# A change to a kernel

A Trainium2 kernel in Tile for eight cores. Each change is traced through the code before it is run; then its result is given, and at the end why.

## The inputs

From the reference program:

~~~python
kernel_name = 'mk_recurrent_d1_jaxref_r8_d90832'
~~~

The reference program's inputs, by name, type and shape, before any split over the cores:

~~~text
L0_attn_hidden_states: bfloat16 [8, 512, 128]
L0_attn_Wq: bfloat16 [128, 128]
L0_attn_bq: bfloat16 [128]
L0_attn_Wk: bfloat16 [128, 128]
L0_attn_bk: bfloat16 [128]
L0_attn_Wv: bfloat16 [128, 128]
L0_attn_bv: bfloat16 [128]
L0_attn_Wo: bfloat16 [384, 128]
L0_attn_bo: bfloat16 [128]
L0_attn_Wg: bfloat16 [128, 3]
L0_attn_bg: bfloat16 [3]
L0_attn_Wc: bfloat16 [512, 128]
L0_attn_bc: bfloat16 [128]
L0_attn_Ws: bfloat16 [128, 1]
L0_attn_bs: bfloat16 [1]
L0_ffn_Wq: bfloat16 [1024, 128]
L0_ffn_keys: bfloat16 [8, 32, 2, 64]
L0_ffn_W_down: bfloat16 [8192, 128]
L0_ffn_W_up: bfloat16 [8192, 128]
~~~

## The kernel

This version passes the check below.

~~~python
import numpy as np
import concourse.bass as bass
import concourse.tile as tile
from concourse import mybir
from concourse.kernels.custom_comms.mesh import tile_mesh_allgather_device
F = mybir.dt.float32
B = mybir.dt.bfloat16
H = mybir.dt.float16
A = mybir.AluOpType
AF = mybir.ActivationFunctionType
X = mybir.AxisListType.X
SCALE = float(1.0 / np.sqrt(8.0))
PAD = -60000.0
NE = 57
E0, A0, B0, V0, U0, NR = 32, 41, 57, 73, 89, 105
def input_shard_spec():
    return {"L0_attn_hidden_states": (("core_a", "core_b", "hbm"), None, None)}
def candidates():
    rows = [(2, 2), (2, 3), (2, 4), None, None, None, (4, 2), (3, 2), (3, 3)]
    rows += [(0, j) for j in range(16)]
    rows += [(i, 0) for i in range(1, 16)] + [None]
    rows += [(1, j) for j in range(1, 8)] + [None] * 3 + [(i, 1) for i in range(7, 1, -1)]
    assert len(rows) == NE
    return rows
def constants():
    idn = np.eye(128, dtype=np.float16)
    tri = (np.arange(128)[:, None] < np.arange(128)[None, :]).astype(np.float16)
    iota = np.broadcast_to(np.arange(64, dtype=np.float16), (128, 64))
    sel = np.zeros((256, NE), np.float16)
    for e, ij in enumerate(candidates()):
        if ij is not None:
            sel[ij[0] * 16 + ij[1], e] = 1.0
    sel = sel.reshape(2, 128, NE).transpose(1, 0, 2).reshape(128, 2 * NE)
    return np.concatenate([idn, tri, iota, sel], axis=1)
def window_mask():
    w = np.arange(4)[:, None]
    q = np.arange(128)[None, :]
    k = np.arange(80)[None, :]
    ind = (q // 32 == w).astype(np.float32)
    msk = np.where((k >= 16 * w) & (k < 16 * w + 32), 0.0, -1.0e30).astype(np.float32)
    return np.concatenate([ind, msk], axis=1)
def kernel(tc, ins, outs):
    nc = tc.nc
    out = outs[0]
    x = ins["L0_attn_hidden_states"]
    g = lambda n: ins["L0_attn_" + n]
    wdn, wup, wqf, keys = (ins["L0_ffn_" + n] for n in ("W_down", "W_up", "Wq", "keys"))
    ctab = constants()
    NCST = ctab.shape[1]
    cst = nc.inline_tensor(ctab, name="cst")
    wmk = nc.inline_tensor(window_mask(), name="wmk")
    mm = nc.tensor.matmul
    act = nc.scalar.activation
    vtt = nc.vector.tensor_tensor
    with tc.tile_pool(name="sb", bufs=1) as sb, tc.tile_pool(
        name="ps", bufs=8, space=bass.MemoryType.PSUM
    ) as psp:
        def T(name, shape, dt):
            return sb.tile(shape, dt, name=name)
        def bank(name, shape, dt=F):
            return psp.tile(shape, dt, name=name, tag="bank")
        nc.scalar.preload_act_table_set("natural_log_exp_and_others")
        xs = T("xs", [128, 4, 128], B)
        nc.sync.dma_start(
            out=xs[:].rearrange("p (a b) d -> p a (b d)", a=2),
            in_=x[0].rearrange("(a p b) d -> p a (b d)", a=2, b=2),
        )
        cs = T("cs", [128, NCST], H)
        nc.sync.dma_start(out=cs[:], in_=cst[:, :])
        keyn = T("keyn", [128, 2, 128], B)
        nc.sync.dma_start(
            out=keyn[:], in_=keys[:, :, :, :].rearrange("(a h) k p d -> (h k) a (p d)", a=2)
        )
        wqr = T("wqr", [128, 8, 128], B)
        wq_v = wqf[:, :].rearrange("(p h d) k -> p d h k", p=2, h=8)
        for p in range(2):
            nc.sync.dma_start(out=wqr[64 * p : 64 * p + 64], in_=wq_v[p])
        wa = T("wa", [128, 3, 128], B)
        for i, n in enumerate(("Wq", "Wk", "Wv")):
            nc.sync.dma_start(out=wa[:, i, :], in_=g(n)[:, :])
        wdr = T("wdr", [128, 2, 128], B)
        nc.sync.dma_start(out=wdr[:], in_=wdn[0:256, :].rearrange("(c r) d -> r c d", c=2))
        wur = T("wur", [128, 2, 128], B)
        nc.sync.dma_start(out=wur[:], in_=wup[0:256, :].rearrange("(c r) d -> r c d", c=2))
        wo = T("wo", [128, 3, 128], B)
        nc.sync.dma_start(out=wo[:], in_=g("Wo")[:, :].rearrange("(c d) k -> d c k", c=3))
        wc = T("wc", [128, 4, 128], B)
        nc.sync.dma_start(out=wc[:], in_=g("Wc")[:, :].rearrange("(c d) k -> d c k", c=4))
        wm = T("wm", [4, 208], F)
        nc.sync.dma_start(out=wm[:], in_=wmk[:, :])
        epsc = T("epsc", [128, 1], F)
        nc.vector.memset(epsc[:], 1e-5)
        ones = T("ones", [128, 128], H)
        nc.vector.memset(ones[:], 1.0)
        half = T("half", [128, 4], F)
        nc.vector.memset(half[:], -0.5)
        ws2 = T("ws2", [128, 2], B)
        nc.gpsimd.dma_start(out=ws2[:, 0:1], in_=g("Ws")[:, :])
        bcol = T("bcol", [128, 3], B)
        for i, n in enumerate(("bq", "bc", "bv")):
            nc.gpsimd.dma_start(out=bcol[:, i : i + 1], in_=g(n)[:].rearrange("(d o) -> d o", o=1))
        wg = T("wg", [128, 3], B)
        nc.gpsimd.dma_start(out=wg[:], in_=g("Wg")[:, :])
        brow = T("brow", [1, 132], B)
        nc.gpsimd.dma_start(out=brow[:, 128:131], in_=g("bg")[:].rearrange("(o d) -> o d", o=1))
        nc.gpsimd.dma_start(out=brow[:, 0:128], in_=g("bo")[:].rearrange("(o d) -> o d", o=1))
        idh, trih, ioh = cs[:, 0:128], cs[:, 128:256], cs[:, 256:320]
        selm = lambda c: cs[:, 320 + NE * c : 320 + NE * (c + 1)]
        st = T("st", [128, 4, 6], F)
        mv = T("mv", [128, 4, 2], F)
        lv = T("lv", [128, 4], F)
        rstd = T("rstd", [128, 4], F)
        xnh = T("xnh", [128, 4, 128], H)
        xth = T("xth", [128, 512], H)
        def ln_half(a):
            for c in (2 * a, 2 * a + 1):
                nc.vector.bn_stats(st[:, c, :], xs[:, c, :])
            for c in (2 * a, 2 * a + 1):
                nc.vector.bn_aggr(mv[:, c, :], st[:, c, :])
            s2 = slice(2 * a, 2 * a + 2)
            act(lv[:, s2], mv[:, s2, 1], AF.Ln, bias=epsc[:])
            act(rstd[:, s2], lv[:, s2], AF.Exp, scale=-0.5)
            for c in (2 * a, 2 * a + 1):
                nc.vector.tensor_scalar(
                    xnh[:, c, :], xs[:, c, :], mv[:, c, 0:1], rstd[:, c : c + 1], A.subtract, A.mult
                )
            xt_ps = bank(f"xt_ps{a}", [128, 2, 128])
            for b in range(2):
                mm(xt_ps[:, b, :], xnh[:, 2 * a + b, :], idh, start=True, stop=True)
            nc.scalar.copy(
                xth[:, 256 * a : 256 * a + 256].rearrange("d (p b) -> d b p", b=2), xt_ps[:]
            )
        def xtile(c):
            a, b = c // 2, c % 2
            return xth[:, 256 * a : 256 * a + 256].rearrange("d (p b) -> d b p", b=2)[:, b, :]
        ln_half(0)
        kt_ps = bank("kt_ps", [128, 256])
        for a in range(2):
            mm(kt_ps[:, 128 * a : 128 * a + 128], keyn[:, a, :], idh, start=True, stop=True)
        kt = T("kt", [128, 256], B)
        nc.scalar.copy(kt[:], kt_ps[:])
        mh = T("mh", [128, 32, 2, 8], H)
        for p in range(2):
            m_ps = bank(f"m_ps{p}", [128, 8, 32])
            for h in range(8):
                mm(
                    m_ps[:, h, :],
                    wqr[64 * p : 64 * p + 64, h, :],
                    kt[64 * p : 64 * p + 64, 32 * h : 32 * h + 32],
                    start=True,
                    stop=True,
                )
            nc.scalar.copy(mh[:, :, p, :].rearrange("q k h -> q h k"), m_ps[:])
        xab = []
        S_t = []
        for hf in range(2):
            xa = T(f"xa{hf}", [128, 32, 2, 2, 8], H)
            xb = T(f"xb{hf}", [128, 32, 2, 2, 8], H)
            xab.append((xa, xb))
            S = T(f"S{hf}", [128, NR, 16], H)
            S_t.append(S)
        def sims_half(hf):
            xa = xab[hf][0]
            for cc in range(2):
                c = 2 * hf + cc
                s_ps = bank(f"s_ps{c}", [128, 32, 2, 8])
                mm(
                    s_ps[:].rearrange("q k p h -> q (k p h)"),
                    xtile(c),
                    mh[:].rearrange("q k p h -> q (k p h)"),
                    start=True,
                    stop=True,
                )
                nc.scalar.copy(xa[:, :, :, cc, :], s_ps[:])
        sims_half(0)
        ln_half(1)
        sims_half(1)
        for S in S_t:
            for lo, n in ((35, 3), (72, 1), (80, 3)):
                nc.gpsimd.memset(S[:, lo : lo + n, :], PAD)
        def mirror(src, dst, n):
            v = src.rearrange("q (b n) l -> q b n l", n=n)
            w = dst.rearrange("q (b n) l -> q b n l", n=n)
            m = n // 2
            a0, a1 = v[:, :, 0:m, :], v[:, :, m:n, :][:, :, ::-1, :]
            vtt(w[:, :, 0:m, :], a0, a1, A.max)
            vtt(w[:, :, m:n, :][:, :, ::-1, :], a0, a1, A.min)
        def clean(src, dst, n):
            v = src.rearrange("q (b n) l -> q b n l", n=n)
            w = dst.rearrange("q (b n) l -> q b n l", n=n)
            m = n // 2
            vtt(w[:, :, 0:m, :], v[:, :, 0:m, :], v[:, :, m:n, :], A.max)
            vtt(w[:, :, m:n, :], v[:, :, 0:m, :], v[:, :, m:n, :], A.min)
        def sort_half(hf):
            cur, nxt = (t[:].rearrange("q k p c h -> q k (p c h)") for t in xab[hf])
            for n in (2, 4, 8, 16):
                mirror(cur, nxt, n)
                cur, nxt = nxt, cur
                k = n // 2
                while k > 1:
                    clean(cur, nxt, k)
                    cur, nxt = nxt, cur
                    k //= 2
            vtt(nxt[:, 0:16], cur[:, 0:16], cur[:, 16:32][:, ::-1, :], A.max)
            cur, nxt = nxt, cur
            for n in (16, 8, 4, 2):
                clean(cur[:, 0:16], nxt[:, 0:16], n)
                cur, nxt = nxt, cur
            return cur[:, 0:16]
        def cand_half(hf, srt, eng):
            S = S_t[hf]
            tt = eng.tensor_tensor
            sx, sy = srt[:, :, 0:16], srt[:, :, 16:32]
            def bc(ap, n):
                return ap.to_broadcast([128, n, 16])
            zy = lambda j, n=1: S[:, A0 + j : A0 + j + n]
            zx = lambda i, n=1: S[:, B0 - 1 + i : B0 - 1 + i + n]
            tt(S[:, A0 : A0 + 16], sy, bc(sy[:, 0:1], 16), A.subtract)
            tt(S[:, B0 : B0 + 15], sx[:, 1:16], bc(sx[:, 0:1], 15), A.subtract)
            tt(S[:, V0 : V0 + 7], zy(1, 7), bc(zx(1), 7), A.add)
            tt(S[:, V0 + 10 : V0 + 16], zx(2, 6)[:, ::-1], bc(zy(1), 6), A.add)
            tt(S[:, E0 : E0 + 3], zy(2, 3), bc(zx(2), 3), A.add)
            tt(S[:, E0 + 6 : E0 + 8], zx(3, 2)[:, ::-1], bc(zy(2), 2), A.add)
            tt(S[:, E0 + 8 : E0 + 9], zx(3), zy(3), A.add)
        def weights_half(hf):
            S = S_t[hf]
            ex = T(f"ex{hf}", [128, NE, 16], H)
            act(ex[:], S[:, E0 : E0 + NE], AF.Exp)
            W1 = T(f"W1{hf}", [128, 40, 16], H)
            W2 = T(f"W2{hf}", [128, 40, 16], H)
            K = T(f"K{hf}", [128, 48, 16], H)
            vtt(S[:, U0 : U0 + 16], S[:, A0 : A0 + 16], S[:, B0 : B0 + 16][:, ::-1], A.max)
            clean(S[:, V0 : V0 + 32], S[:, 0:32], 16)
            clean(S[:, 0:40], W1[:], 8)
            clean(W1[:], W2[:], 4)
            clean(W2[:], W1[:], 2)
            vtt(K[:, 0:16], W1[:, 0:16], W1[:, 16:32][:, ::-1], A.max)
            vtt(K[:, 16:24], K[:, 0:8], K[:, 8:16], A.min)
            clean(K[:, 16:24], K[:, 24:32], 8)
            clean(K[:, 24:32], K[:, 16:24], 4)
            clean(K[:, 16:24], K[:, 24:32], 2)
            nc.gpsimd.tensor_copy(K[:, 37:38], S[:, E0 + 8 : E0 + 9])
            vtt(K[:, 32:37], K[:, 26:31], W1[:, 32:37][:, ::-1], A.min)
            vtt(K[:, 38:42], K[:, 31:35], K[:, 34:38], A.max)
            vtt(K[:, 42:44], K[:, 38:40], K[:, 40:42], A.max)
            vtt(K[:, 44:45], K[:, 42:43], K[:, 43:44], A.max)
            mk = T(f"mk{hf}", [128, NE, 16], H)
            vtt(mk[:], S[:, E0 : E0 + NE], K[:, 44:45].to_broadcast([128, NE, 16]), A.is_ge)
            w = T(f"w{hf}", [128, NE, 16], H)
            vtt(w[:], ex[:], mk[:], A.mult)
            den = T(f"den{hf}", [128, 16], F)
            nc.vector.tensor_reduce(den[:], w[:].rearrange("q e l -> q l e"), axis=X, op=A.add)
            rd = T(f"rd{hf}", [128, 1, 16], H)
            with nc.allow_low_precision("softmax weights are held in fp16"):
                nc.vector.reciprocal(rd[:, 0, :], den[:])
            wn = T(f"wn{hf}", [128, NE, 2, 8], H)
            vtt(wn[:].rearrange("q e c h -> q e (c h)"), w[:], rd[:].to_broadcast([128, NE, 16]), A.mult)
            return wn
        idf = T("idf", [128, 128], F)
        nc.gpsimd.tensor_copy(idf[:], idh)
        nc.gpsimd.memset(ws2[:, 1:2], 1.0)
        wmb = T("wmb", [4, 208], B)
        nc.gpsimd.tensor_copy(wmb[:], wm[:])
        bcf = T("bcf", [128, 1], F)
        nc.gpsimd.tensor_copy(bcf[:], bcol[:, 1:2])
        srt0 = sort_half(0)
        cand_half(0, srt0, nc.gpsimd)
        wdu_ps = bank("wdu_ps", [128, 256])
        for c in range(2):
            mm(wdu_ps[:, 0:NE], wdr[:, c, :], selm(c), start=(c == 0), stop=(c == 1))
        for c in range(2):
            mm(wdu_ps[0:NE, 128:256], selm(c), wur[:, c, :], start=(c == 0), stop=(c == 1))
        wdt = T("wdt", [128, NE], B)
        nc.scalar.copy(wdt[:], wdu_ps[:, 0:NE])
        wu = T("wu", [NE, 128], B)
        nc.scalar.copy(wu[:], wdu_ps[0:NE, 128:256])
        ht_ps = bank("ht_ps", [NE, 512])
        mm(ht_ps[:], wdt[:], xth[:], start=True, stop=True)
        gt = T("gt", [NE, 512], F)
        act(gt[:], ht_ps[:], AF.Gelu)
        g_ps = bank("g_ps", [128, 4, 3])
        for c in range(4):
            mm(g_ps[:, c, :], ones[0:1, :], brow[:, 128:131], start=True, stop=False)
            mm(g_ps[:, c, :], xth[:, 128 * c : 128 * c + 128], wg[:], start=False, stop=True)
        gs = T("gs", [128, 4, 3], F)
        act(gs[:], g_ps[:], AF.Tanh, scale=0.5)
        sm = T("sm", [128, 10], F)
        nc.gpsimd.memset(sm[:], 1.0)
        nc.gpsimd.tensor_scalar(gs[:], gs[:], 0.5, 0.5, A.mult, A.add)
        gsum = T("gsum", [128, 4], F)
        nc.gpsimd.tensor_tensor(gsum[:], gs[:, :, 0], gs[:, :, 1], A.add)
        nc.gpsimd.tensor_tensor(gsum[:], gsum[:], gs[:, :, 2], A.add)
        nc.gpsimd.tensor_scalar(sm[:, 6:10], gsum[:], 1e-6, None, A.add)
        xr_ps = bank("xr_ps", [128, 4, 128])
        for c in range(4):
            mm(xr_ps[:, c, :], xs[:, c, :], idh, start=True, stop=True)
        xrt = T("xrt", [128, 4, 128], B)
        nc.scalar.copy(xrt[:], xr_ps[:])
        u_ps = bank("u_ps", [128, 8])
        for c in range(4):
            mm(u_ps[:, c : c + 1], xrt[:, c, :], ws2[:, 0:1], start=True, stop=True)
        mm(u_ps[:, 4:5], ones[:], ws2[:, 0:1], start=True, stop=True)
        ncol = T("ncol", [128, 6], F)
        nc.vector.tensor_copy(ncol[:, 4:5], u_ps[:, 4:5])
        nc.vector.scalar_tensor_tensor(
            ncol[:, 0:4], mv[:, :, 0], ncol[:, 4:5], u_ps[:, 0:4], A.mult, A.subtract
        )
        nc.gpsimd.tensor_tensor(ncol[:, 0:4], ncol[:, 0:4], rstd[:], A.mult)
        sc_ps = bank("sc_ps", [128, 512])
        for c in range(4):
            mm(
                sc_ps[:, 128 * c : 128 * c + 128],
                ncol[:, c : c + 1].to_broadcast([128, 128]),
                idf[:],
                start=True,
                stop=True,
            )
        lg = T("lg", [128, 4], F)
        junk = T("junk", [128, 512], H)
        for c in range(4):
            act(junk[:], sc_ps[:], AF.Sign, bias=ncol[:, c : c + 1], scale=-1.0, accum_out=lg[:, c : c + 1])
        mt = T("mt", [128, 2, 2], H)
        mtf = T("mtf", [128, 4], F)
        nc.vector.tensor_scalar(mt[:].rearrange("p a b -> p (a b)"), lg[:], -384.0, None, A.is_le)
        nc.vector.tensor_scalar(mtf[:], lg[:], -384.0, None, A.is_le)
        pos_ps = bank("pos_ps", [128, 2, 2])
        kw = dict(skip_group_check=True)
        mm(pos_ps[:], trih, mt[:, :, 0:1].to_broadcast([128, 2, 2]), start=True, stop=False, **kw)
        mm(pos_ps[:], trih, mt[:, :, 1:2].to_broadcast([128, 2, 2]), start=False, stop=False, **kw)
        for b in range(2):
            mm(pos_ps[:, 1, :], ones[:], mt[:, 0, b : b + 1].to_broadcast([128, 2]), start=False, stop=False, **kw)
        mm(pos_ps[:, :, 1], idh, mt[:, :, 0], start=False, stop=True, **kw)
        pos = T("pos", [128, 4], F)
        nc.vector.tensor_copy(pos[:], pos_ps[:].rearrange("p a b -> p (a b)"))
        sel = T("sel", [128, 4, 64], H)
        for c in range(4):
            nc.vector.tensor_scalar(
                sel[:, c, :], ioh, pos[:, c : c + 1], mtf[:, c : c + 1], A.is_equal, A.mult
            )
        wt_ps = bank("wt_ps", [128, 3, 128])
        for i in range(3):
            mm(wt_ps[:, i, :], wa[:, i, :], idh, start=True, stop=True)
        wt = T("wt", [128, 3, 128], B)
        nc.scalar.copy(wt[:], wt_ps[:])
        av_ps = bank("av_ps", [128, 512])
        wo_f = wo[:].rearrange("d c k -> d (c k)")
        mm(av_ps[:, 0:128], wt[:, 0, :], wt[:, 1, :], start=True, stop=True)
        mm(av_ps[:, 128:512], wt[:, 2, :], wo_f, start=True, stop=True)
        av = T("av", [128, 512], H)
        nc.scalar.copy(av[:], av_ps[:])
        qa = av[:, 0:128]
        vo_w = lambda i: av[:, 128 + 128 * i : 256 + 128 * i]
        cb_ps = bank("cb_ps", [128, 512])
        mm(cb_ps[:, 384:385], wt[:, 1, :], bcol[:, 0:1], start=True, stop=True)
        mm(cb_ps[0:1, 0:384], bcol[:, 2:3], wo_f, start=True, stop=True)
        cq = T("cq", [128, 1], F)
        nc.scalar.copy(cq[:], cb_ps[:, 384:385])
        bvo = T("bvo", [1, 384], H)
        nc.scalar.copy(bvo[:], cb_ps[0:1, 0:384])
        xc_ps = bank("xc_ps", [128, 512])
        for c in range(4):
            mm(xc_ps[:, 128:192], xnh[:, c, :], sel[:, c, :], start=(c == 0), stop=(c == 3))
        for r in range(4):
            mm(
                xc_ps[:, 0:128],
                wc[:, r, :],
                xth[:].rearrange("d (n r) -> d r n", r=4)[:, r, :],
                start=(r == 0),
                stop=(r == 3),
            )
        xc = T("xc", [128, 192], H)
        act(xc[:, 0:128], xc_ps[:, 0:128], AF.Identity, bias=bcf[:])
        nc.scalar.copy(xc[:, 128:192], xc_ps[:, 128:192])
        q_ps = bank("q_ps", [128, 512])
        mm(q_ps[:, 0:272], qa, xth[:, 0:272], start=True, stop=True)
        mm(q_ps[:, 272:464], qa, xc[:], start=True, stop=True)
        qw = T("qw", [128, 16, 32], H)
        act(qw[:, :, 0:16], q_ps[:, 0:256].rearrange("d (w i) -> d w i", i=16), AF.Identity, bias=cq[:])
        act(qw[:, :, 16:32], q_ps[:, 16:272].rearrange("d (w i) -> d w i", i=16), AF.Identity, bias=cq[:])
        qc = T("qc", [128, 192], H)
        act(qc[:], q_ps[:, 272:464], AF.Identity, bias=cq[:])
        vw_ps = bank("vw_ps", [80, 4, 128])
        for i in range(4):
            mm(vw_ps[:, i, :], ones[0:1, 0:80], bvo[:, 256:384], start=True, stop=False)
            mm(vw_ps[:, i, :], xth[:, 64 * i : 64 * i + 80], vo_w(2), start=False, stop=True)
        vw = T("vw", [80, 4, 128], H)
        nc.scalar.copy(vw[:], vw_ps[:])
        vc_ps = bank("vc_ps", [128, 2, 128])
        for i, (lo, n) in enumerate(((0, 128), (128, 64))):
            mm(vc_ps[0:n, i, :], ones[0:1, 0:n], bvo[:, 128 * i : 128 * i + 128], start=True, stop=False)
            mm(vc_ps[0:n, i, :], xc[:, lo : lo + n], vo_w(i), start=False, stop=True)
        vc = T("vc", [128, 2, 128], H)
        nc.scalar.copy(vc[:, 0, :], vc_ps[:, 0, :])
        nc.scalar.copy(vc[0:64, 1, :], vc_ps[0:64, 1, :])
        a_ps = bank("a_ps", [128, 512])
        for i in range(4):
            o = a_ps[:, 80 * i : 80 * i + 80]
            mm(o, wmb[:, 0:128], wmb[:, 128:208], start=True, stop=False)
            mm(
                o,
                qw[:, 4 * i : 4 * i + 4, :].rearrange("d w i -> d (w i)"),
                xth[:, 64 * i : 64 * i + 80],
                start=False,
                stop=True,
            )
        mm(a_ps[:, 320:448], qc[:, 0:128], xc[:, 0:128], start=True, stop=True)
        mm(a_ps[0:64, 448:512], qc[:, 128:192], xc[:, 128:192], start=True, stop=True)
        mx = T("mx", [128, 6], F)
        nc.gpsimd.memset(mx[:], 0.0)
        nc.vector.reduce_max(mx[:, 0:4], a_ps[:, 0:320].rearrange("q (g k) -> q g k", g=4), axis=X)
        nc.vector.reduce_max(mx[:, 4:5], a_ps[:, 320:448], axis=X)
        nc.vector.reduce_max(mx[0:64, 5:6], a_ps[0:64, 448:512], axis=X)
        nmx = T("nmx", [128, 6], F)
        nc.gpsimd.tensor_scalar(nmx[:], mx[:], -SCALE, None, A.mult)
        pr = T("pr", [128, 512], H)
        cuts = [(80 * i, 80, 128) for i in range(4)] + [(320, 128, 128), (448, 64, 64)]
        for i, (lo, n, rows) in enumerate(cuts):
            act(
                pr[0:rows, lo : lo + n],
                a_ps[0:rows, lo : lo + n],
                AF.Exp,
                bias=nmx[0:rows, i : i + 1],
                scale=SCALE,
                accum_out=sm[0:rows, i : i + 1],
            )
        rc = T("rc", [128, 10], F)
        nc.vector.reciprocal(rc[:], sm[:])
        fac = T("fac", [128, 6], F)
        ptt = nc.gpsimd.tensor_tensor
        ptt(fac[:, 0:4], rc[:, 0:4], rc[:, 6:10], A.mult)
        ptt(fac[:, 0:4], fac[:, 0:4], gs[:, :, 2], A.mult)
        ptt(fac[:, 4:6], rc[:, 4:6], gs[:, 0, 0:2], A.mult)
        ptt(fac[:, 4:6], fac[:, 4:6], rc[:, 6:7].to_broadcast([128, 2]), A.mult)
        pg = T("pg", [128, 512], H)
        for i, (lo, n, rows) in enumerate(cuts):
            nc.vector.tensor_scalar(
                pg[0:rows, lo : lo + n], pr[0:rows, lo : lo + n], fac[0:rows, i : i + 1], None, A.mult
            )
        pt_ps = bank("pt_ps", [128, 704], H)
        for i in range(4):
            nc.tensor.transpose(pt_ps[0:80, 128 * i : 128 * i + 128], pg[:, 80 * i : 80 * i + 80], idh)
        nc.tensor.transpose(pt_ps[:, 512:640], pg[:, 320:448], idh)
        nc.tensor.transpose(pt_ps[0:64, 640:704], pg[0:64, 448:512], idh[0:64, 0:64])
        pt = T("pt", [128, 704], H)
        nc.scalar.copy(pt[0:80, 0:512], pt_ps[0:80, 0:512])
        nc.scalar.copy(pt[:, 512:640], pt_ps[:, 512:640])
        nc.scalar.copy(pt[0:64, 640:704], pt_ps[0:64, 640:704])
        y_ps = bank("y_ps", [128, 4, 128])
        for c in range(4):
            a, b = c // 2, c % 2
            o = y_ps[:, c, :]
            mm(o, ones[0:1, :], brow[:, 0:128], start=True, stop=False, **kw)
            mm(o, xtile(c), idh, start=False, stop=False, **kw)
            even = lambda lo, n, rows: pt[0:rows, lo : lo + n].rearrange("k (p b) -> k b p", b=2)[:, b, :]
            if a == 0:
                mm(y_ps[0:64, c, :], even(512, 128, 128), vc[:, 0, :], start=False, stop=False, **kw)
                mm(y_ps[0:32, c, :], even(640, 64, 64), vc[0:64, 1, :], start=False, stop=False, **kw)
            for s in range(2):
                gi = 2 * a + s
                mm(
                    y_ps[64 * s : 64 * s + 64, c, :], even(128 * gi, 128, 80), vw[:, gi, :],
                    start=False, stop=(s == 1), **kw,
                )
        st2 = T("st2", [128, 4, 6], F)
        mv2 = T("mv2", [128, 4, 2], F)
        rs2 = T("rs2", [128, 4], F)
        for c in range(4):
            nc.vector.bn_stats(st2[:, c, :], y_ps[:, c, :])
            nc.vector.bn_aggr(mv2[:, c, :], st2[:, c, :])
        nc.gpsimd.tensor_scalar(rs2[:], mv2[:, :, 1], 4e-6, None, A.add)
        nc.gpsimd.tensor_tensor(rs2[:], rs2[:], half[:], A.pow)
        nc.gpsimd.tensor_scalar(rs2[:], rs2[:], 0.5, None, A.mult)
        nb2 = T("nb2", [128, 4], F)
        nc.gpsimd.tensor_tensor(nb2[:], mv2[:, :, 0], rs2[:], A.mult)
        nc.gpsimd.tensor_scalar(nb2[:], nb2[:], -1.0, None, A.mult)
        sh = T("sh", [128, 4, 128], H)
        for c in range(4):
            act(sh[:, c, :], y_ps[:, c, :], AF.Identity, bias=nb2[:, c : c + 1], scale=rs2[:, c : c + 1])
        srt1 = sort_half(1)
        cand_half(1, srt1, nc.vector)
        def final_half(hf, wn):
            res = T(f"res{hf}", [128, 2, 128], B)
            wt_acc = bank(f"wt_acc{hf}", [NE, 2, 128])
            for cc in range(2):
                for h in range(8):
                    mm(wt_acc[:, cc, :], wn[:, :, cc, h], idh, start=(h == 0), stop=(h == 7))
            at = T(f"at{hf}", [NE, 2, 128], H)
            vtt(
                at[:], wt_acc[:],
                gt[:, 256 * hf : 256 * hf + 256].rearrange("e (p b) -> e b p", b=2), A.mult,
            )
            f_ps = bank(f"f_ps{hf}", [128, 2, 128])
            for cc in range(2):
                mm(f_ps[:, cc, :], at[:, cc, :], wu[:], start=True, stop=True)
            th = T(f"th{hf}", [128, 2, 128], H)
            act(th[:], f_ps[:], AF.Tanh, scale=0.5)
            u = T(f"u{hf}", [128, 2, 128], H)
            nc.vector.scalar_tensor_tensor(u[:], th[:], 1.0, f_ps[:], A.add, A.mult)
            sl = slice(2 * hf, 2 * hf + 2)
            v = T(f"v{hf}", [128, 2, 128], H)
            vtt(v[:], u[:], sh[:, sl, :], A.mult)
            vtt(res[:], v[:], xs[:, sl, :], A.add)
            every = T(f"every{hf}", [128, 8, 256], B)
            tile_mesh_allgather_device(
                tc, every[:], res[:].rearrange("p c d -> p (c d)"), "R p f -> S p R f",
                replica_groups=[list(range(8))],
            )
            nc.sync.dma_start(
                out=out[:, 256 * hf : 256 * hf + 256, :].rearrange("r (p b) d -> p r (b d)", b=2),
                in_=every[:],
            )
        wn0 = weights_half(0)
        final_half(0, wn0)
        wn1 = weights_half(1)
        final_half(1, wn1)
~~~

## The check

Each version is built for the chip and then run in the instruction-level simulator with its race detector on. The run must end, and the outputs must be finite and agree with the reference within bounds. A version can fail by a data race, a semaphore race, a deadlock, NaN or inf, wrong values, a read of memory that it has not written, or a refusal by the build. The simulator fills memory that was never written with NaN and refuses most reads of bytes that still belong to an earlier tile. Tile gives a tile its slot at its first write; tiles of one tag take their slots in the order in which the code first writes them, while other ready work may be reordered; a deadlock over slots is found when the kernel is built. The race detector takes semaphore waits and drains, with what follows from them, as order. Queue order serves between TensorE's matmuls and transposes, except in the row-tile case below; on another engine it does not order a compute instruction's write after an earlier compute instruction's read, whatever the distance. It also counts as data races, when nothing orders them, two engines on one PSUM bank and 32-partition quadrant, reads included; two matmuls from different row tiles of one tiling mode into one bank and quadrant; and two Pool instructions in which different Q7 cores both read or both write the same 16 partitions, the cores being counted from each operand's start partition. A wait on an engine's compute instruction covers its earlier compute instructions. Most reads of SBUF or PSUM bytes last written under another tensor's name are refused, padding included.

## Change 1, to the kernel above

~~~diff
--- before.py
+++ after.py
@@ -2,7 +2,11 @@
 import concourse.bass as bass
 import concourse.tile as tile
 from concourse import mybir
-from concourse.kernels.custom_comms.mesh import tile_mesh_allgather_device
+from concourse.libnrt import (
+    PhysicalAddress,
+    get_dma_mask_from_physical,
+    logical_to_physical_core_id,
+)
 F = mybir.dt.float32
 B = mybir.dt.bfloat16
 H = mybir.dt.float16
@@ -500,16 +504,44 @@
             v = T(f"v{hf}", [128, 2, 128], H)
             vtt(v[:], u[:], sh[:, sl, :], A.mult)
             vtt(res[:], v[:], xs[:, sl, :], A.add)
-            every = T(f"every{hf}", [128, 8, 256], B)
-            tile_mesh_allgather_device(
-                tc, every[:], res[:].rearrange("p c d -> p (c d)"), "R p f -> S p R f",
-                replica_groups=[list(range(8))],
-            )
-            nc.sync.dma_start(
-                out=out[:, 256 * hf : 256 * hf + 256, :].rearrange("r (p b) d -> p r (b d)", b=2),
-                in_=every[:],
-            )
-        wn0 = weights_half(0)
-        final_half(0, wn0)
-        wn1 = weights_half(1)
-        final_half(1, wn1)
+            return res
+        every = [T(f"every{hf}", [128, 8, 256], B) for hf in range(2)]
+        def send_half(cc, hf, res):
+            sem = cc.sems[hf]
+            for arm in tc.SwitchCoreId([mybir.EngineType.Pool, mybir.EngineType.SP], n=128):
+                rank = arm.logical % 8
+                first = arm.logical - rank
+                dst = logical_to_physical_core_id(first, arm.node_id_4, trn_type="TRN2")
+                pa = PhysicalAddress.from_phys(dst, node_id=arm.node_id_4)
+                mask = get_dma_mask_from_physical(int(arm) % 128, dst)
+                cc.remote_dma(
+                    every[hf][:, rank, :],
+                    res[:].rearrange("p c d -> p (c d)"),
+                    remote_sem=sem,
+                    dma_engine_mask=mask,
+                    pid=pa.pnc,
+                    routing_id=pa.rid,
+                )
+                if rank == 0:
+                    total = sum(
+                        bin(
+                            get_dma_mask_from_physical(
+                                logical_to_physical_core_id(first + r, arm.node_id_4, trn_type="TRN2"), dst
+                            )
+                        ).count("1")
+                        for r in range(8)
+                    )
+                    cc.wait_inc(sem, total, acquire=[every[hf][:]])
+                    nc.sync.dma_start(
+                        out=out[:, 256 * hf : 256 * hf + 256, :].rearrange("r (p b) d -> p r (b d)", b=2),
+                        in_=every[hf][:],
+                    )
+        with tc.collective(
+            replica_groups=[list(range(8))], shared_outs=[e[:] for e in every], sems=2
+        ) as cc:
+            wn0 = weights_half(0)
+            res0 = final_half(0, wn0)
+            send_half(cc, 0, res0)
+            wn1 = weights_half(1)
+            res1 = final_half(1, wn1)
+            send_half(cc, 1, res1)
~~~

### Trace

1. Hunks in order.
- Hunk 1 swaps the `tile_mesh_allgather_device` import for `PhysicalAddress`, `get_dma_mask_from_physical` and `logical_to_physical_core_id`.
- Hunk 2 makes `final_half` end at `return res`, so its `every{hf}` tile, its allgather and its output DMA go.
- It creates `every0` and `every1`, [128, 8, 256] bf16, outside `final_half`, under the same names.
- It adds `send_half`: a per-core switch over Pool and SP, one `cc.remote_dma` per core to the group's first core, and on rank 0 a `cc.wait_inc` and the output DMA.
- It puts both halves of weights, final and send inside one `tc.collective` with two semaphores.
- No PSUM bank, pool tag or compute instruction is altered.

2. Values sent. `res` is [128, 2, 128] bf16, filled by `vtt(res[:], v[:], xs[:, sl, :], A.add)` on VectorE. `res[:].rearrange("p c d -> p (c d)")` is [128, 256]. The destination `every[hf][:, rank, :]` is also [128, 256] bf16. There is no cast and the element counts agree. The new DMA reads `res`, a tracked tile, so the read waits for the VectorE write. `res0` and `res1` carry separate names in a bufs=1 pool, so half 1 does not overwrite the source of half 0.

3. Core arithmetic. With logical ids 0 to 7: logical 0 gives rank 0, first 0; logical 3 gives rank 3, first 0; logical 7 gives rank 7, first 0. With a later arm, logical 13, rank is 5 and first is 8. Every core of a group therefore addresses the same core `first`. Slots 0 to 7 of `every[hf]` are filled by distinct ranks, rank 0's own share included, because the `remote_dma` call stands outside `if rank == 0`. No slot stays unwritten on rank 0, and no two senders overlap.

4. Does a peer's `every` address match rank 0's? The program is one for all cores, with `every` allocated once, before the switch, and listed in `shared_outs=[e[:] for e in every]`. The arms differ in what they send, not in what they allocate. The address of slot `rank` is therefore the same expression on each core. How the collective gives these tiles their slots is inside `tc.collective`, which is not printed.

5. Semaphore for half 0. `sem = cc.sems[0]`; each core sends once with `remote_sem=sem` and a mask from `get_dma_mask_from_physical(int(arm) % 128, dst)`. Rank 0 waits for `total`, the sum over r = 0..7 of the set bits of the mask from core `first + r` to `dst`. The sender's mask uses `int(arm) % 128` as source, while the sum uses `logical_to_physical_core_id(first + r, ...)`. These agree if `int(arm)` is the physical id, as the pairing with `arm.logical` suggests. If each engine in the mask posts one increment, the count is exact. The Trainium skill says that each participating engine's last descriptor is a strongly ordered +1 which lands after that engine's data, so a full total means all data landed. The unit that `remote_dma` uses is not printed.

6. Can half 1 meet half 0's wait? Half 1 uses `cc.sems[1]` with its own total. A fast peer that sends half 1 early raises only the second semaphore. The first semaphore receives just eight sends, and its wait asks for all of them, so no partial fill can satisfy it. This meets the DMA page's warning about one semaphore shared by two transfers in flight. The suspicion of a semaphore race closes on `sem = cc.sems[hf]`.

7. Reading `every` on rank 0. `cc.wait_inc(sem, total, acquire=[every[hf][:]])` precedes the `nc.sync.dma_start` that reads `every[hf][:]`. The acquire names the whole tile, all 8 slots, so the reader is tied to the wait. The acquire covers slots 1 to 7, which other cores wrote. On ranks 1 to 7 nothing reads `every`, so its unwritten bytes there are harmless.

8. Early arrival: could a peer write `every` on rank 0 before that memory is free? `every0` and `every1` have no earlier user under their names, and `shared_outs` declares them at the collective's entry. The handshake that lets a sender start is in the collective's code, which is left out. Nothing printed removes it.

9. Deadlock. In each arm a core sends first, and only then does rank 0 wait. Ranks 1 to 7 wait for no data. Rank 0's wait for half 0 depends on eight sends, each depending on its own core's compute and on the handshake that lets a sender start. SP on rank 0 blocks at the half 0 wait, then stores, then proceeds to half 1; its remaining work before that point is the earlier input loads, already issued. Half 1's send on rank 0 may queue behind the half 0 wait, but half 0 on the peers does not need half 1 from rank 0. No cycle forms. Only Pool and SP are named in the switch, and no compute on other engines is inside an arm.

10. Hardware rules. Source and destination are SBUF, with the partition in dim 0 and the last dim contiguous over 256 elements. No transposing DMA stands in the code: `nc.tensor.transpose` is a TensorE instruction, and the rearranged loads carry no transpose flag. The remote-write and crossbar-transpose hazard therefore does not arise. The SBUF sum does not grow: two tiles of 4096 bytes per partition existed before as `every0` and `every1`.

11. The output. Before, every core held all eight ranks' rows and stored all of `out`. Now the store sits under `if rank == 0`, so cores 1 to 7 write nothing to `out`. If each core's copy is compared, seven copies would be unwritten memory, which would show as NaN. If the replicated result is read from the first core alone, it is complete: half 0 covers rows 0..255, half 1 rows 256..511, and all eight ranks are in dim 0. The printed lines specify a sharding only for the input, and the comparison code is left out.

12. Rows on rank 0. The store keeps `"r (p b) d -> p r (b d)"` with b=2; `every` holds (c d) = 256 elements per rank in the same order as before. Values for rank 0 are unchanged from the allgather.

13. Weighing. The transport is consistent by the printed lines: distinct slots, one semaphore per half, a count built from the same mask function, and an acquire over the whole tile. The riskiest new access is the store's read of `every[hf][:]`, closed by `cc.wait_inc(sem, total, acquire=[every[hf][:]])`. The main remaining doubt is the missing store on ranks 1 to 7, which would bring NaN if those copies are compared. No printed line requires them, so a pass is forecast with moderate confidence.

Verdict before the run: it passes the check (chance of passing: 62 in 100).

### Result

The version passed the check.

## Why change 1 passed

A near version read memory that it had not written, or went out of bounds:

~~~text
concourse.bass_interp.WorkerFailure: Worker process crashed during simulation: 6 (exit code 1), 8 (exit code 1)
Worker 6 raised RuntimeError: Attempt to read data for sbuf tensor every0_526 (id: 75) accessed memory that's uninitialized
(The other workers' errors are in this exception's `raised`, and on stderr.)
~~~

From that version to this one:

~~~diff
--- before.py
+++ after.py
@@ -509,5 +509,5 @@
         def send_half(cc, hf, res):
             sem = cc.sems[hf]
-            for arm in tc.SwitchCoreId([mybir.EngineType.Pool], n=128):
+            for arm in tc.SwitchCoreId([mybir.EngineType.Pool, mybir.EngineType.SP], n=128):
                 rank = arm.logical % 8
                 first = arm.logical - rank
@@ -533,9 +533,8 @@
                     )
                     cc.wait_inc(sem, total, acquire=[every[hf][:]])
-        def store_half(hf):
-            nc.sync.dma_start(
-                out=out[:, 256 * hf : 256 * hf + 256, :].rearrange("r (p b) d -> p r (b d)", b=2),
-                in_=every[hf][:],
-            )
+                    nc.sync.dma_start(
+                        out=out[:, 256 * hf : 256 * hf + 256, :].rearrange("r (p b) d -> p r (b d)", b=2),
+                        in_=every[hf][:],
+                    )
         with tc.collective(
             replica_groups=[list(range(8))], shared_outs=[e[:] for e in every], sems=2
@@ -544,7 +543,5 @@
             res0 = final_half(0, wn0)
             send_half(cc, 0, res0)
-            store_half(0)
             wn1 = weights_half(1)
             res1 = final_half(1, wn1)
             send_half(cc, 1, res1)
-            store_half(1)
~~~

The place most easily broken is the read of `every`. Each core sends its slice only to `first`, so only there do all eight slots of `every[hf]` get written; on the other seven cores no printed line writes that tile. The version holds because `if rank == 0:` encloses the store, so the seven never read it.

The near version kept the store in `store_half`, called after the switch on every core. There the source was unwritten, and the message says so: a read of `every0_526` that is "uninitialized", on worker 6; worker 8 crashed too, but its error is not shown. The message names the tile but not the instruction; the store of half 0 is the only printed reader of `every0`, and moving it into the arm removed the fault. Moving the store into the arm is why `mybir.EngineType.SP` joins the switch.

On the first core the order comes from `acquire=[every[hf][:]]`. `cc.wait_inc` itself executes nothing; the store, a later read of the acquired buffer, waits for that arm's count. `total` sums the mask bits of all eight senders, so the store waits for every slot. Each half has its own semaphore, so neither count can fill the other. The deciding rule, no read of memory never written, is the checker's and is what the message reports.

On a chip. No chip run of this version is shown, and a pass in the simulator leaves that open.

The trace in hindsight. Step 7 decided it: "On ranks 1 to 7 nothing reads `every`", with the acquire covering the eight slots on rank 0.

Step 9 is false where it says "SP on rank 0 blocks at the half 0 wait": `cc.wait_inc` holds no engine by default, and it is the store on SP that waits for the count. Its "may queue behind the half 0 wait" falls too, since that wait does not run on Pool. The finding of no cycle stands.

The result settles step 11's doubt: this check accepts no store on the seven other cores. Steps 4, 5, 8 and 11 rested partly on left-out lines: the slots of shared tiles, the increments per send, the opening handshake and the comparison.

To carry over. When an allgather becomes a send to one core, check that every reader of the gathered buffer stands in the arm of the core that receives it, and that this arm's wait acquires the whole buffer.
